# A change to a kernel

A Trainium2 kernel in Tile for eight cores. Each change is traced through the code before it is run; then its result is given, and at the end why.

## The inputs

From the reference program:

~~~python
kernel_name = 'mk_xattn_ffn_d1_seqx_r8_a8bc39'
~~~

The reference program's inputs, by name, type and shape, before any split over the cores:

~~~text
x: bfloat16 [8, 128, 256]
ctx_2048: bfloat16 [8, 128, 256]
L0_xattn_Wh: bfloat16 [2, 128, 128]
L0_xattn_wg_w: bfloat16 [256, 256]
L0_xattn_wo_w: bfloat16 [256, 256]
L0_xattn_gn_gamma: bfloat16 [256]
L0_xattn_gn_beta: bfloat16 [256]
L0_ffn_gate_w: bfloat16 [64, 256]
L0_ffn_w_gate_up: bfloat16 [64, 352, 256]
L0_ffn_w_down: bfloat16 [64, 256, 176]
L0_ffn_ws_gate_up: bfloat16 [704, 256]
L0_ffn_ws_down: bfloat16 [256, 352]
~~~

## The kernel

This version passes the check below.

~~~python
import numpy as np
import concourse.bass as bass
from concourse import mybir
BF = mybir.dt.bfloat16
F32 = mybir.dt.float32
ACTF = mybir.ActivationFunctionType
ALU = mybir.AluOpType
AX = mybir.AxisListType
CORES = ("core_a", "core_b", "hbm")
B, S, D, HD, H = 8, 128, 256, 128, 2
SL = 16
FF = 176
SLOTS = 32
def input_shard_spec():
    return {
        "x": (None, CORES, None),
        "L0_ffn_w_gate_up": (CORES, None, None),
        "L0_ffn_w_down": (CORES, None, None),
    }
def _mask_table():
    gam = 1.0 - 2.0 ** (-5.0 - np.arange(H, dtype=np.float64))
    idx = np.arange(S, dtype=np.float64)
    expo = idx[None, :] - idx[:, None]
    d = np.where(expo[None] <= 0, gam[:, None, None] ** expo[None], 0.0)
    dn = d / np.sqrt(d.sum(-1))[:, None, :] / np.sqrt(float(HD))
    m = dn.transpose(2, 0, 1)
    m = m.reshape(S, H, 8, SL).transpose(2, 0, 1, 3).reshape(8 * S, 1, H * SL)
    return np.concatenate([m, -m], axis=1).astype(np.float32)
ET = mybir.EngineType
def kernel(tc, ins, outs):
    nc = tc.nc
    with tc.sbuf_pool(name="sb", bufs=1) as sb, tc.psum_pool(name="ps", bufs=7) as ps, tc.psum_pool(name="psc", bufs=1) as psc:
        with tc.manual_schedule():
            _kernel(nc, tc, ins, outs, sb, ps, psc)
def _kernel(nc, tc, ins, outs, sb, ps, psc):
    out = outs[0]
    x_d, ctx_d = ins["x"], ins["ctx_2048"]
    wh_d, wg_d, wo_d = ins["L0_xattn_Wh"], ins["L0_xattn_wg_w"], ins["L0_xattn_wo_w"]
    gam_d, bet_d = ins["L0_xattn_gn_gamma"], ins["L0_xattn_gn_beta"]
    gate_d = ins["L0_ffn_gate_w"]
    wgu_d, wdn_d = ins["L0_ffn_w_gate_up"], ins["L0_ffn_w_down"]
    wsgu_d, wsdn_d = ins["L0_ffn_ws_gate_up"], ins["L0_ffn_ws_down"]
    mask_d = nc.inline_tensor(_mask_table(), name="decay_mask")
    V, A, P, SP = nc.vector, nc.scalar, nc.gpsimd, nc.sync
    mm = nc.tensor.matmul
    tp = nc.tensor.transpose
    def T(shape, dt, name):
        return sb.tile(shape, dt, name=name)
    def psf(name):
        return ps.tile([128, 512], F32, name=name, tag="bank")
    def psb(name):
        return ps.tile([128, 1024], BF, name=name, tag="bank")
    def cp(eng, dst, src):
        (A.copy if eng == "A" else V.tensor_copy)(dst, src)
    xall = T([128, 8, D], BF, "xall")
    rall = T([128, 8, 8], BF, "rall")
    z = T([128, 4, 2, 2, D], BF, "z")
    fin = T([128, B, D], BF, "fin")
    xs = T([128, D], BF, "xs")
    kn = T([128, B, D], BF, "kn")
    wh = T([128, H, HD], BF, "wh")
    wg = T([128, 2, D], BF, "wg")
    wo = T([128, 2, D], BF, "wo")
    gat2 = T([128, D], BF, "gat2")
    maskt = T([128, 2, H * SL], F32, "maskt")
    na = T([128, 8, D], BF, "na")
    nb = T([128, 8, D], BF, "nb")
    ncc = T([128, 8, D], BF, "ncc")
    dn = T([128, 8, 2, FF], BF, "dn")
    wsn = T([88, 8, D], BF, "wsn")
    wsd = T([128, 2, 352], BF, "wsd")
    gb = T([128, 2, 2], BF, "gb")
    ident = T([128, 128], BF, "ident")
    ones = T([128, 128], BF, "ones")
    A.dma_start(out=wh[:], in_=wh_d[:, :, :].rearrange("h d e -> d h e"))
    SP.dma_start(out=xs[:], in_=x_d[:, :, :].rearrange("b s d -> (b s) d"))
    A.dma_start(out=kn[:, 0:4], in_=ctx_d[0:4].rearrange("b t d -> t b d"))
    SP.dma_start(out=kn[:, 4:8], in_=ctx_d[4:8].rearrange("b t d -> t b d"))
    V.memset(ones[:], 1.0)
    P.affine_select(ident[:], ones[:], pattern=[[-1, 128]], compare_op=ALU.is_equal, fill=0.0, base=0, channel_multiplier=1)
    with nc.allow_non_contiguous_dma(reason="512 scalars"):
        P.dma_start(out=gb[:, 0], in_=gam_d[:].rearrange("(c p) -> p c", p=128))
        P.dma_start(out=gb[:, 1], in_=bet_d[:].rearrange("(c p) -> p c", p=128))
    V.memset(ncc[32:64], 0.0)
    pid = nc.sync.partition_id()
    SP.dma_start(out=wg[:], in_=wg_d[:, :].rearrange("(c p) n -> p c n", p=128))
    SP.dma_start(out=maskt[:], in_=mask_d[bass.ds(pid * 128, 128), :, :])
    SP.dma_start(out=wo[:], in_=wo_d[:, :].rearrange("(c p) n -> p c n", p=128))
    SP.dma_start(out=gat2[:], in_=gate_d[:, :].unsqueeze(0).to_broadcast([2, 64, D]))
    SP.dma_start(out=na[:], in_=wgu_d[:, 0:128, :].rearrange("e f h -> f e h"))
    SP.dma_start(out=nb[:], in_=wgu_d[:, FF:FF + 128, :].rearrange("e f h -> f e h"))
    SP.dma_start(out=wsn[:], in_=wsgu_d[:, :].rearrange("(c p) h -> p c h", p=88))
    SP.dma_start(out=ncc[0:48], in_=wgu_d[:, 128:FF, :].rearrange("e f h -> f e h"))
    SP.dma_start(out=ncc[64:112], in_=wgu_d[:, FF + 128:2 * FF, :].rearrange("e f h -> f e h"))
    SP.dma_start(out=dn[:], in_=wdn_d[:, :, :].rearrange("e (p t) f -> p e t f", t=2))
    SP.dma_start(out=wsd[:], in_=wsdn_d[:, :].rearrange("(p t) f -> p t f", t=2))
    lt = T([128, 128], BF, "lt")
    iot = T([128, SLOTS, 16], BF, "iot")
    zer = T([128, HD], BF, "zer")
    slot = T([128, 2], F32, "slot")
    sidx = T([128, 2], mybir.dt.int32, "sidx")
    vone = T([128, 1], BF, "vone")
    eps = T([128, 1], F32, "eps")
    dum = T([128, 1], F32, "dum")
    V.memset(vone[:], 1.0 / D)
    eps3 = T([128, 1], F32, "eps3")
    mhalf = T([128, 1], F32, "mhalf")
    ebase = T([128, 64], F32, "ebase")
    V.memset(eps[:], 1e-5)
    V.memset(eps3[:], 1e-3)
    V.memset(mhalf[:], -0.5)
    V.memset(ebase[:], float(np.e))
    V.memset(zer[:], 0.0)
    A.activation(dum[:], eps[:], ACTF.Silu)
    P.iota(sidx[:], pattern=[[0, 2]], base=0, channel_multiplier=1)
    a1s = [T([112, 512], BF, f"a1_{q}") for q in range(4)]
    gbf = T([128, 2], F32, "gbf")
    cctx = tc.collective(replica_groups=[list(range(8))], shared_outs=[xall[:], rall[:], z[:], fin[:]], sems=9)
    cc = cctx.__enter__()
    pc = psc.tile([128, 512], F32, name="p_c")
    def warm(n):
        for _ in range(n):
            mm(pc[:, 0:128], ones[:], ones[:], start=True, stop=True)
    wgt = T([128, 8, 2, 384], BF, "wgt")
    wd0 = T([128, 8, D], BF, "wd0")
    wd1 = T([112, 8, D], BF, "wd1")
    wst = T([128, 2, 8, 88], BF, "wst")
    wsdt = T([88, 4, D], BF, "wsdt")
    def p_gu(src, n, lo, c, g):
        def go(eng):
            pp = psb(f"p_gu{lo}_{c}{g}")
            for i in range(4):
                tp(pp[:, i * n:(i + 1) * n], src[0:n, 4 * g + i, c * 128:(c + 1) * 128], ident[0:n, 0:n])
            cp(eng, wgt[:, 4 * g:4 * g + 4, c, lo:lo + n], pp[:, 0:4 * n].rearrange("p (e f) -> p e f", e=4))
        return go
    def p_dn(q, k):
        def go(eng):
            pp = psb(f"p_dn{q}{k}")
            lo, n, dst = (0, 128, wd0) if k == 0 else (64, 112, wd1)
            for i in range(4):
                tp(pp[0:n, i * 128:(i + 1) * 128], dn[:, 2 * q + i // 2, i % 2, lo:lo + n], ident[:])
            cp(eng, dst[:, 2 * q:2 * q + 2], pp[0:n, 0:512].rearrange("p (e f) -> p e f", e=2))
        return go
    def p_ws(c, g):
        def go(eng):
            pp = psb(f"p_ws{c}{g}")
            for i in range(4):
                tp(pp[:, i * 88:(i + 1) * 88], wsn[:, 4 * g + i, c * 128:(c + 1) * 128], ident[0:88, 0:88])
            cp(eng, wst[:, c, 4 * g:4 * g + 4], pp[:, 0:352].rearrange("p (i f) -> p i f", i=4))
        return go
    def p_wsd(g):
        def go(eng):
            pp = psb(f"p_wsd{g}")
            for i in range(4):
                tp(pp[0:88, i * 128:(i + 1) * 128], wsd[:, i % 2, (2 * g + i // 2) * 88:(2 * g + i // 2 + 1) * 88], ident[:])
            cp(eng, wsdt[:, 2 * g:2 * g + 2], pp[0:88, 0:512].rearrange("p (i f) -> p i f", i=2))
        return go
    prep = [p_gu(na, 128, 0, c, 0) for c in range(2)]
    prep += [p_gu(nb, 128, 128, c, 0) for c in range(2)]
    prep += [p_gu(na, 128, 0, c, 1) for c in range(2)]
    prep += [p_gu(ncc, 112, 256, c, 0) for c in range(2)]
    prep += [p_ws(c, g) for g in range(2) for c in range(2)]
    prep += [p_dn(0, k) for k in range(2)]
    prep += [p_gu(nb, 128, 128, c, 1) for c in range(2)]
    prep += [p_gu(ncc, 112, 256, c, 1) for c in range(2)]
    prep += [p_wsd(g) for g in range(2)]
    prep += [p_dn(q, k) for q in range(1, 4) for k in range(2)]
    def fill(engs):
        for e in engs:
            if prep:
                prep.pop(0)(e)
    def rstd(name, src, e):
        t = T([128, 1], F32, name)
        P.tensor_tensor(t[:], src, e[:], op=ALU.add)
        P.tensor_tensor(t[:], t[:], mhalf[:], op=ALU.pow)
        return t
    def ksplit(q):
        pk = psb(f"p_kt{q}")
        for i in range(4):
            tp(pk[:, i * 128:(i + 1) * 128], kn[:, 2 * q + i // 2, (i % 2) * 128:(i % 2 + 1) * 128], ident[:])
        return pk
    kt = T([128, B, H, 128], BF, "kt")
    def kcopy(eng, q, pk):
        cp(eng, kt[:, 2 * q:2 * q + 2], pk[:, 0:512].rearrange("p (b h t) -> p b h t", b=2, h=2))
    warm(26)
    p0 = psb("p_wht")
    for h in range(H):
        tp(p0[:, h * 128:(h + 1) * 128], wh[:, h], ident[:])
    warm(4)
    wht = T([128, H, HD], BF, "wht")
    A.copy(wht[:], p0[:, 0:256].rearrange("p (h e) -> p h e", h=2))
    st = T([128, 6], F32, "ln1_st")
    V.bn_stats(st[:], xs[:])
    mv = T([128, 2], F32, "ln1_mv")
    V.bn_aggr(mv[:], st[:])
    r = rstd("ln1_r", mv[:, 1:2], eps)
    P.iota(iot[:], pattern=[[1, SLOTS], [0, 16]], base=1, channel_multiplier=0, allow_small_or_imprecise_dtypes=True)
    rs = T([128, H], F32, "rs")
    V.tensor_reduce(rs[:], wh[:], axis=AX.X, op=ALU.add)
    xn = T([128, D], BF, "xn")
    V.tensor_scalar(xn[:], xs[:], mv[:, 0:1], r[:], op0=ALU.subtract, op1=ALU.mult)
    nrs = T([128, H], F32, "nrs")
    V.tensor_single_scalar(nrs[:], rs[:], -1.0 / D, op=ALU.mult)
    p1 = psf("p_g")
    for h in range(H):
        mm(p1[:, h * 128:(h + 1) * 128], wht[:, h], wht[:, h], start=True, stop=True)
    p2 = psb("p_xt")
    for h in range(H):
        tp(p2[:, h * 128:(h + 1) * 128], xn[:, h * 128:(h + 1) * 128], ident[:])
    xt = T([128, H, 128], BF, "xt")
    V.tensor_copy(xt[:], p2[:, 0:256].rearrange("p (h e) -> p h e", h=2))
    wc = T([128, H, D], BF, "wc")
    def wcen(eng, h, g):
        eng.tensor_scalar(wc[:, h, g * HD:(g + 1) * HD], wh[:, h] if g == h else zer[:], nrs[:, h:h + 1], None, op0=ALU.add)
    wcen(P, 0, 0)
    wcen(P, 0, 1)
    P.tensor_copy(gbf[:], gb[:, 0])
    gm = T([128, H, HD], BF, "gm")
    A.copy(gm[:], p1[:, 0:256].rearrange("p (h e) -> p h e", h=2))
    pk0, pk1 = ksplit(0), ksplit(1)
    kcopy("A", 0, pk0)
    kcopy("V", 1, pk1)
    p3 = psf("p_u")
    for h in range(H):
        mm(p3[:, h * 128:(h + 1) * 128], gm[:, h], xt[:, h], start=True, stop=True)
    pk2 = ksplit(2)
    u = T([128, H, 128], BF, "u")
    V.tensor_copy(u[:], p3[:, 0:256].rearrange("p (h e) -> p h e", h=2))
    pk3 = ksplit(3)
    kcopy("A", 2, pk2)
    kcopy("V", 3, pk3)
    p7 = psf("p_w")
    for n in range(2):
        for c in range(2):
            mm(p7[:, n * 128:(n + 1) * 128], wg[:, c, n * 128:(n + 1) * 128], xt[:, c], start=(c == 0), stop=(c == 1))
    warm(3)
    p4 = psf("p_s")
    for h in range(H):
        for b in range(B):
            mm(p4[:, h * SL:(h + 1) * SL], kt[:, b, h], u[:, h, b * SL:(b + 1) * SL], start=(b == 0), stop=(b == B - 1))
    warm(5)
    wcen(V, 1, 0)
    am = T([128, 2, H * SL], F32, "am")
    V.tensor_tensor(am[:], p4[:, 0:H * SL].unsqueeze(1).to_broadcast([128, 2, H * SL]), maskt[:], op=ALU.mult)
    at = T([128, H * SL], BF, "at")
    V.scalar_tensor_tensor(at[:], am[:, 0], 1.0, am[:, 1], op0=ALU.max, op1=ALU.max)
    wr = T([128, 2, 128], BF, "wr")
    A.activation(wr[:], p7[:, 0:256].rearrange("p (n t) -> p n t", n=2), ACTF.Relu)
    wog = T([128, 2, D], BF, "wog")
    wob = T([128, 2, D], BF, "wob")
    for n in range(2):
        A.activation(wog[:, n], wo[:, n], ACTF.Copy, scale=gbf[:, n:n + 1])
    for n in range(2):
        P.tensor_scalar(wob[:, n], wo[:, n], gb[:, 1, n:n + 1], None, op0=ALU.mult)
    wcen(V, 1, 1)
    gsum = T([128, 1], F32, "gsum")
    V.tensor_reduce(gsum[:], gat2[:], axis=AX.X, op=ALU.add)
    p5 = psf("p_z")
    for h in range(H):
        for b in range(B):
            mm(p5[:, h * 128 + b * SL:h * 128 + (b + 1) * SL], kn[:, b, h * 128:(h + 1) * 128], at[:, h * SL:(h + 1) * SL], start=True, stop=True)
    zt = T([128, H, 128], BF, "zt")
    A.copy(zt[:, 1], p5[:, 128:256])
    V.tensor_copy(zt[:, 0], p5[:, 0:128])
    gmean = T([128, 1], F32, "gmean")
    V.tensor_single_scalar(gmean[:], gsum[:], 1.0 / D, op=ALU.mult)
    gcen = T([128, D], F32, "gcen")
    V.tensor_scalar(gcen[:], gat2[:], gmean[:], None, op0=ALU.subtract)
    ghl = T([128, D], BF, "ghl")
    P.tensor_copy(ghl[:], gcen[:])
    P.tensor_tensor(ghl[64:128], gcen[64:128], ghl[64:128], op=ALU.subtract)
    fill("A")
    p6 = psf("p_o")
    for n in range(2):
        for h in range(H):
            mm(p6[:, n * 128:(n + 1) * 128], wc[:, h, n * 128:(n + 1) * 128], zt[:, h], start=(h == 0), stop=(h == 1))
    p6v = p6[:, 0:256].rearrange("p (n t) -> p n t", n=2)
    yt = T([128, 2, 128], BF, "yt")
    V.tensor_tensor(yt[:], p6v, wr[:], op=ALU.mult)
    sq = T([128, 2, 128], BF, "sq")
    A.activation(sq[:], p6v, ACTF.Square)
    pr = psf("p_wb")
    for c in range(2):
        mm(pr[:, 0:D], wr[:, c], wob[:, c], start=(c == 0), stop=(c == 1))
    fill("A")
    xr = T([128, D], F32, "xr")
    V.tensor_tensor(xr[:], pr[:, 0:D], xs[:], op=ALU.add)
    p8 = psf("p_wo")
    for c in range(2):
        mm(p8[:, 0:D], yt[:, c], wog[:, c], start=(c == 0), stop=(c == 1))
    pv = psf("p_var")
    for c in range(2):
        mm(pv[:, 0:1], sq[:, c], vone[:], start=(c == 0), stop=(c == 1))
    vo = T([128, 1], F32, "gn_v")
    V.tensor_copy(vo[:], pv[:, 0:1])
    ro = rstd("gn_r", vo[:], eps3)
    pg = psb("p_gt")
    for c in range(2):
        tp(pg[:, c * 128:(c + 1) * 128], ghl[:, c * 128:(c + 1) * 128], ident[:])
    gt = T([128, 2, 2, 64], BF, "gt")
    A.copy(gt[:], pg[:, 0:256].rearrange("p (c k e) -> p c k e", c=2, k=2))
    fill("A")
    x1 = T([128, D], BF, "x1")
    V.scalar_tensor_tensor(x1[:], p8[:, 0:D], ro[:], xr[:], op0=ALU.mult, op1=ALU.add)
    px = psb("p_x1t")
    for c in range(2):
        tp(px[:, c * 128:(c + 1) * 128], x1[:, c * 128:(c + 1) * 128], ident[:])
    fill("A")
    x1t = T([128, 2, 128], BF, "x1t")
    V.tensor_copy(x1t[:], px[:, 0:256].rearrange("p (c t) -> p c t", c=2))
    st2 = T([128, 6], F32, "ln2_st")
    V.bn_stats(st2[:], x1[:])
    mv2 = T([128, 2], F32, "ln2_mv")
    V.bn_aggr(mv2[:], st2[:])
    r2 = rstd("ln2_r", mv2[:, 1:2], eps)
    P.affine_select(lt[:], ones[:], pattern=[[1, 128]], compare_op=ALU.is_gt, fill=0.0, base=0, channel_multiplier=-1)
    x2 = T([128, D], BF, "x2")
    V.tensor_scalar(x2[:], x1[:], mv2[:, 0:1], r2[:], op0=ALU.subtract, op1=ALU.mult)
    inc = cc.remote_dma_broadcast_einops(xall[:], x2[:], remote_sem=cc.sems[0], repeat="R p f -> S p R f")
    cc.wait_inc(cc.sems[0], inc, acquire=[xall[:]])
    pl = psf("p_lg")
    for c in range(2):
        for k in range(2):
            mm(pl[:, 0:64], x1t[:, c], gt[:, c, k], start=(c == 0 and k == 0), stop=(c == 1 and k == 1))
    fill("AA")
    lg = pl[:, 0:64]
    m8 = T([128, 8], F32, "m8")
    V.max(out=m8[:], in_=lg)
    msk = T([128, 64], BF, "msk")
    V.tensor_scalar(msk[:], lg, m8[:, 5:6], None, op0=ALU.is_ge)
    prk = psf("p_rk")
    mm(prk[:, 0:64], lt[:], msk[:], start=True, stop=True)
    eln = T([128, 64], F32, "eln")
    V.tensor_scalar(eln[:], lg, m8[:, 0:1], r2[:], op0=ALU.subtract, op1=ALU.mult)
    r1 = T([128, 64], BF, "r1")
    V.scalar_tensor_tensor(r1[:], prk[:, 0:64], 1.0, msk[:], op0=ALU.add, op1=ALU.mult)
    inc = cc.remote_dma_broadcast_einops(rall[:], r1[:], remote_sem=cc.sems[1], rearrange="R p (S e) -> S p R e")
    cc.wait_inc(cc.sems[1], inc, acquire=[rall[:]])
    ex = T([128, 64], F32, "ex")
    P.tensor_tensor(ex[:], ebase[:], eln[:], op=ALU.pow)
    pz = psb("p_x2t")
    for c in range(2):
        tp(pz[:, c * 128:(c + 1) * 128], x2[:, c * 128:(c + 1) * 128], ident[:])
    r1e = T([128, 8, 8, 16], BF, "r1e")
    wre = T([128, 8, 8, 16], BF, "wre")
    P.tensor_copy(r1e[:], r1[:].rearrange("p (r e) -> p e r", r=8).unsqueeze(3).to_broadcast([128, 8, 8, 16]))
    x2t = T([128, 2, 128], BF, "x2t")
    V.tensor_copy(x2t[:], pz[:, 0:256].rearrange("p (c t) -> p c t", c=2))
    fill("VAV")
    esum = T([128, 1], F32, "esum")
    V.tensor_reduce(esum[:], ex[:], axis=AX.X, op=ALU.add)
    exm = T([128, 64], F32, "exm")
    s6 = T([128, 1], F32, "s6")
    V.scalar_tensor_tensor(exm[:], ex[:], 1.0, msk[:], op0=ALU.mult, op1=ALU.mult, accum_out=s6[:])
    den = T([128, 1], F32, "den")
    V.scalar_tensor_tensor(den[:], esum[:], 1e-20, s6[:], op0=ALU.mult, op1=ALU.add)
    rden = T([128, 1], F32, "rden")
    V.reciprocal(rden[:], den[:])
    wts = T([128, 8, 8], BF, "wts")
    V.tensor_scalar(wts[:].rearrange("p e r -> p r e"), exm[:].rearrange("p (r e) -> p r e", r=8), rden[:], None, op0=ALU.mult)
    P.tensor_copy(wre[:], wts[:].unsqueeze(3).to_broadcast([128, 8, 8, 16]))
    for q in range(4):
        P.memset(a1s[q][:], 0.0)
    V.tensor_single_scalar(sidx[:], sidx[:], 15, op=ALU.bitwise_and)
    V.tensor_single_scalar(slot[:, 0:1], sidx[:, 0:1], 1.0, op=ALU.add)
    V.tensor_single_scalar(slot[:, 1:2], sidx[:, 1:2], 17.0, op=ALU.add)
    fill("AVAVA")
    pd = T([128, 4, SLOTS, 8, 2], BF, "pd")
    xd = T([128, 2, 4, 8, 2, 2, 16], BF, "xd")
    y = T([128, 4, 2, 2, D], BF, "y")
    acts = {}
    def onehot(q):
        V.tensor_tensor(pd[:, q], rall[:, :, 2 * q:2 * q + 2].unsqueeze(1).to_broadcast([128, SLOTS, 8, 2]),
                        iot[:].rearrange("p j (s e) -> p j s e", e=2), op=ALU.is_equal)
    def dispatch(q, engs):
        for c in range(2):
            pq = psf(f"p_xd{q}{c}")
            for s in range(8):
                mm(pq[:, s * 64:(s + 1) * 64], xall[:, s, c * 128:(c + 1) * 128], pd[:, q, :, s].rearrange("p j e -> p e j"), start=True, stop=True)
            cp(engs[c], xd[:, c, q].rearrange("p s e h j -> p (s e h j)"), pq[:])
    def gateup(q):
        g0, tl, u0 = psf(f"p_g0{q}"), psf(f"p_tl{q}"), psf(f"p_u0{q}")
        for dst, lo, n in ((g0, 0, 128), (tl, 256, 112), (u0, 128, 128)):
            for k in range(2):
                for c in range(2):
                    mm(dst[0:n, k * 256:(k + 1) * 256], wgt[:, 2 * q + k, c, lo:lo + n],
                       xd[:, c, q, :, k].rearrange("p s h j -> p h s j"), start=(c == 0), stop=(c == 1))
        s0 = T([128, 512], BF, f"s0_{q}")
        s1 = T([48, 512], BF, f"s1_{q}")
        a0 = T([128, 512], BF, f"a0_{q}")
        a1 = a1s[q]
        A.activation(s0[:], g0[:], ACTF.Silu)
        A.activation(s1[:], tl[0:48, :], ACTF.Silu)
        V.tensor_tensor(a1[64:112, :], tl[64:112, :], s1[:], op=ALU.mult)
        V.tensor_tensor(a0[:], u0[:], s0[:], op=ALU.mult)
        acts[q] = (a0, a1)
    def send(q, k0, k1, sem):
        inc = cc.remote_dma_broadcast_einops(z[:, q, k0:k1].rearrange("p k h d -> p (k h d)"), y[:, q, k0:k1].rearrange("p k h d -> p (k h d)"),
                                             remote_sem=sem, rearrange="R (S p) f -> S (R p) f")
        cc.wait_inc(sem, inc, acquire=[z[:, q, k0:k1]])
    def down(q, last=False):
        a0, a1 = acts[q]
        for k in range(2):
            e = 2 * q + k
            py = psf(f"p_y{e}")
            for hf in range(2):
                cols = slice(k * 256 + hf * 128, k * 256 + (hf + 1) * 128)
                mm(py[:, hf * 256:(hf + 1) * 256], a0[:, cols], wd0[:, e], start=True, stop=False)
                mm(py[:, hf * 256:(hf + 1) * 256], a1[:, cols], wd1[:, e], start=False, stop=True)
            if last:
                A.copy(y[:, q, k, 0], py[:, 0:256])
                V.tensor_copy(y[:, q, k, 1], py[:, 256:512])
                send(q, k, k + 1, cc.sems[2 + q + k])
            else:
                cp("V" if k == 0 else "A", y[:, q, k], py[:].rearrange("p (h d) -> p h d", h=2))
        if not last:
            send(q, 0, 2, cc.sems[2 + q])
    pwt = T([128, 8, 2, 128], BF, "pwt")
    def combine(q, last):
        for k in range(2):
            for hf in range(2):
                mm(pc[:, 0:D], pwt[:, 2 * q + k, hf], z[:, q, k, hf], start=False, stop=(last and k == 1 and hf == 1))
    sg, su = psf("p_sg"), psf("p_su")
    for dst, o in ((sg, 0), (su, 4)):
        for i in range(4):
            for c in range(2):
                mm(dst[0:88, i * 128:(i + 1) * 128], wst[:, c, o + i], x2t[:, c], start=(c == 0), stop=(c == 1))
    ssil = T([88, 4, 128], BF, "ssil")
    A.activation(ssil[:], sg[0:88, :].rearrange("p (i t) -> p i t", i=4), ACTF.Silu)
    sact = T([88, 4, 128], BF, "sact")
    V.tensor_tensor(sact[:], su[0:88, :].rearrange("p (i t) -> p i t", i=4), ssil[:], op=ALU.mult)
    pr1, pwv = psb("p_r1t"), psb("p_wtt")
    for e in range(8):
        tp(pr1[:, e * 128:(e + 1) * 128], r1e[:, e].rearrange("p r j -> p (r j)"), ident[:])
    r1t = T([128, 8, 128], BF, "r1t")
    wtt = T([128, 8, 128], BF, "wtt")
    po = T([128, 2, 8, 128], BF, "po")
    onehot(0)
    dispatch(0, "AV")
    for q in range(1, 4):
        onehot(q)
    dispatch(1, "AV")
    V.tensor_copy(r1t[:], pr1[:].rearrange("p (e t) -> p e t", e=8))
    gateup(0)
    for e in range(8):
        tp(pwv[:, e * 128:(e + 1) * 128], wre[:, e].rearrange("p r j -> p (r j)"), ident[:])
    A.copy(wtt[:], pwv[:].rearrange("p (e t) -> p e t", e=8))
    for hf in range(2):
        V.tensor_scalar(po[:, hf], r1t[:], slot[:, hf:hf + 1], None, op0=ALU.is_equal)
        P.tensor_tensor(pwt[:, :, hf], po[:, hf], wtt[:], op=ALU.mult)
    fill("AVAVAV")
    gateup(1)
    dispatch(2, "AA")
    fill("AV")
    for i in range(4):
        mm(pc[:, 0:D], sact[:, i], wsdt[:, i], start=(i == 0), stop=False)
    down(0)
    gateup(2)
    dispatch(3, "AA")
    fill("AVAV")
    down(1)
    gateup(3)
    down(2)
    down(3, True)
    for q in range(4):
        combine(q, q == 3)
    fo = T([128, D], BF, "fo")
    V.tensor_tensor(fo[:].rearrange("p (k t) -> p t k", t=2), pc[:, 0:D].rearrange("p (t k) -> p t k", t=2),
                    x1[:].rearrange("p (k t) -> p t k", t=2), op=ALU.add)
    for h in range(2):
        inc = cc.remote_dma_broadcast_einops(fin[:, 4 * h:4 * h + 4], fo[64 * h:64 * h + 64], remote_sem=cc.sems[7 + h],
                                             repeat="R (b s) f -> S (R s) b f", sizes={"s": SL})
        cc.wait_inc(cc.sems[7 + h], inc, acquire=[fin[:, 4 * h:4 * h + 4]])
    cctx.__exit__(None, None, None)
    for h in range(2):
        (SP, A)[h].dma_start(out=out[4 * h:4 * h + 4].rearrange("b p d -> p b d"), in_=fin[:, 4 * h:4 * h + 4])
~~~

## The check

Each version is built for the chip and then run in the instruction-level simulator with its race detector on. The run must end, and the outputs must be finite and agree with the reference within bounds. A version can fail by a data race, a semaphore race, a deadlock, NaN or inf, wrong values, a read of memory that it has not written, or a refusal by the build. The simulator fills memory that was never written with NaN and refuses most reads of bytes that still belong to an earlier tile. Tile gives a tile its slot at its first write; tiles of one tag take their slots in the order in which the code first writes them, while other ready work may be reordered; a deadlock over slots is found when the kernel is built.

## Change 1, to the kernel above

~~~diff
--- before.py
+++ after.py
@@ -104,14 +104,10 @@
     dum = T([128, 1], F32, "dum")
     V.memset(vone[:], 1.0 / D)
     eps3 = T([128, 1], F32, "eps3")
-    mhalf = T([128, 1], F32, "mhalf")
-    ebase = T([128, 64], F32, "ebase")
     V.memset(eps[:], 1e-5)
     V.memset(eps3[:], 1e-3)
-    V.memset(mhalf[:], -0.5)
-    V.memset(ebase[:], float(np.e))
     V.memset(zer[:], 0.0)
-    A.activation(dum[:], eps[:], ACTF.Silu)
+    A.activation(dum[:], eps[:], ACTF.Abs_reciprocal_sqrt)
     P.iota(sidx[:], pattern=[[0, 2]], base=0, channel_multiplier=1)
     a1s = [T([112, 512], BF, f"a1_{q}") for q in range(4)]
     gbf = T([128, 2], F32, "gbf")
@@ -171,8 +167,7 @@
                 prep.pop(0)(e)
     def rstd(name, src, e):
         t = T([128, 1], F32, name)
-        P.tensor_tensor(t[:], src, e[:], op=ALU.add)
-        P.tensor_tensor(t[:], t[:], mhalf[:], op=ALU.pow)
+        A.activation(t[:], src, ACTF.Abs_reciprocal_sqrt, bias=e[:], scale=1.0)
         return t
     def ksplit(q):
         pk = psb(f"p_kt{q}")
@@ -188,12 +183,12 @@
         tp(p0[:, h * 128:(h + 1) * 128], wh[:, h], ident[:])
     warm(4)
     wht = T([128, H, HD], BF, "wht")
-    A.copy(wht[:], p0[:, 0:256].rearrange("p (h e) -> p h e", h=2))
     st = T([128, 6], F32, "ln1_st")
     V.bn_stats(st[:], xs[:])
     mv = T([128, 2], F32, "ln1_mv")
     V.bn_aggr(mv[:], st[:])
     r = rstd("ln1_r", mv[:, 1:2], eps)
+    A.copy(wht[:], p0[:, 0:256].rearrange("p (h e) -> p h e", h=2))
     P.iota(iot[:], pattern=[[1, SLOTS], [0, 16]], base=1, channel_multiplier=0, allow_small_or_imprecise_dtypes=True)
     rs = T([128, H], F32, "rs")
     V.tensor_reduce(rs[:], wh[:], axis=AX.X, op=ALU.add)
@@ -255,13 +250,13 @@
     wcen(V, 1, 1)
     gsum = T([128, 1], F32, "gsum")
     V.tensor_reduce(gsum[:], gat2[:], axis=AX.X, op=ALU.add)
-    p5 = psf("p_z")
+    p5 = [psf(f"p_z{h}") for h in range(H)]
     for h in range(H):
         for b in range(B):
-            mm(p5[:, h * 128 + b * SL:h * 128 + (b + 1) * SL], kn[:, b, h * 128:(h + 1) * 128], at[:, h * SL:(h + 1) * SL], start=True, stop=True)
+            mm(p5[h][:, b * SL:(b + 1) * SL], kn[:, b, h * 128:(h + 1) * 128], at[:, h * SL:(h + 1) * SL], start=True, stop=True)
     zt = T([128, H, 128], BF, "zt")
-    A.copy(zt[:, 1], p5[:, 128:256])
-    V.tensor_copy(zt[:, 0], p5[:, 0:128])
+    A.copy(zt[:, 1], p5[1][:, 0:128])
+    V.tensor_copy(zt[:, 0], p5[0][:, 0:128])
     gmean = T([128, 1], F32, "gmean")
     V.tensor_single_scalar(gmean[:], gsum[:], 1.0 / D, op=ALU.mult)
     gcen = T([128, D], F32, "gcen")
@@ -270,44 +265,44 @@
     P.tensor_copy(ghl[:], gcen[:])
     P.tensor_tensor(ghl[64:128], gcen[64:128], ghl[64:128], op=ALU.subtract)
     fill("A")
-    p6 = psf("p_o")
-    for n in range(2):
-        for h in range(H):
-            mm(p6[:, n * 128:(n + 1) * 128], wc[:, h, n * 128:(n + 1) * 128], zt[:, h], start=(h == 0), stop=(h == 1))
-    p6v = p6[:, 0:256].rearrange("p (n t) -> p n t", n=2)
+    p6 = [psf(f"p_o{i}") for i in range(2)]
+    for i in range(2):
+        for n in range(2):
+            for h in range(H):
+                mm(p6[i][:, n * 128:(n + 1) * 128], wc[:, h, n * 128:(n + 1) * 128], zt[:, h], start=(h == 0), stop=(h == 1))
+    p6v = [p[:, 0:256].rearrange("p (n t) -> p n t", n=2) for p in p6]
     yt = T([128, 2, 128], BF, "yt")
-    V.tensor_tensor(yt[:], p6v, wr[:], op=ALU.mult)
+    V.tensor_tensor(yt[:], p6v[0], wr[:], op=ALU.mult)
     sq = T([128, 2, 128], BF, "sq")
-    A.activation(sq[:], p6v, ACTF.Square)
+    A.activation(sq[:], p6v[1], ACTF.Square)
     pr = psf("p_wb")
     for c in range(2):
         mm(pr[:, 0:D], wr[:, c], wob[:, c], start=(c == 0), stop=(c == 1))
-    fill("A")
     xr = T([128, D], F32, "xr")
     V.tensor_tensor(xr[:], pr[:, 0:D], xs[:], op=ALU.add)
+    warm(2)
+    pv = psf("p_var")
+    for c in range(2):
+        mm(pv[:, 0:1], sq[:, c], vone[:], start=(c == 0), stop=(c == 1))
     p8 = psf("p_wo")
     for c in range(2):
         mm(p8[:, 0:D], yt[:, c], wog[:, c], start=(c == 0), stop=(c == 1))
-    pv = psf("p_var")
-    for c in range(2):
-        mm(pv[:, 0:1], sq[:, c], vone[:], start=(c == 0), stop=(c == 1))
-    vo = T([128, 1], F32, "gn_v")
-    V.tensor_copy(vo[:], pv[:, 0:1])
-    ro = rstd("gn_r", vo[:], eps3)
+    ro = rstd("gn_r", pv[:, 0:1], eps3)
     pg = psb("p_gt")
     for c in range(2):
         tp(pg[:, c * 128:(c + 1) * 128], ghl[:, c * 128:(c + 1) * 128], ident[:])
     gt = T([128, 2, 2, 64], BF, "gt")
-    A.copy(gt[:], pg[:, 0:256].rearrange("p (c k e) -> p c k e", c=2, k=2))
     fill("A")
+    warm(4)
     x1 = T([128, D], BF, "x1")
     V.scalar_tensor_tensor(x1[:], p8[:, 0:D], ro[:], xr[:], op0=ALU.mult, op1=ALU.add)
     px = psb("p_x1t")
     for c in range(2):
         tp(px[:, c * 128:(c + 1) * 128], x1[:, c * 128:(c + 1) * 128], ident[:])
-    fill("A")
+    A.copy(gt[:], pg[:, 0:256].rearrange("p (c k e) -> p c k e", c=2, k=2))
     x1t = T([128, 2, 128], BF, "x1t")
-    V.tensor_copy(x1t[:], px[:, 0:256].rearrange("p (c t) -> p c t", c=2))
+    A.copy(x1t[:], px[:, 0:256].rearrange("p (c t) -> p c t", c=2))
+    warm(4)
     st2 = T([128, 6], F32, "ln2_st")
     V.bn_stats(st2[:], x1[:])
     mv2 = T([128, 2], F32, "ln2_mv")
@@ -322,7 +317,7 @@
     for c in range(2):
         for k in range(2):
             mm(pl[:, 0:64], x1t[:, c], gt[:, c, k], start=(c == 0 and k == 0), stop=(c == 1 and k == 1))
-    fill("AA")
+    fill("AV")
     lg = pl[:, 0:64]
     m8 = T([128, 8], F32, "m8")
     V.max(out=m8[:], in_=lg)
@@ -337,7 +332,9 @@
     inc = cc.remote_dma_broadcast_einops(rall[:], r1[:], remote_sem=cc.sems[1], rearrange="R p (S e) -> S p R e")
     cc.wait_inc(cc.sems[1], inc, acquire=[rall[:]])
     ex = T([128, 64], F32, "ex")
-    P.tensor_tensor(ex[:], ebase[:], eln[:], op=ALU.pow)
+    esum = T([128, 1], F32, "esum")
+    A.activation(ex[:], eln[:], ACTF.Exp, accum_out=esum[:])
+    A.activation(dum[:], esum[:], ACTF.Silu)
     pz = psb("p_x2t")
     for c in range(2):
         tp(pz[:, c * 128:(c + 1) * 128], x2[:, c * 128:(c + 1) * 128], ident[:])
@@ -346,9 +343,7 @@
     P.tensor_copy(r1e[:], r1[:].rearrange("p (r e) -> p e r", r=8).unsqueeze(3).to_broadcast([128, 8, 8, 16]))
     x2t = T([128, 2, 128], BF, "x2t")
     V.tensor_copy(x2t[:], pz[:, 0:256].rearrange("p (c t) -> p c t", c=2))
-    fill("VAV")
-    esum = T([128, 1], F32, "esum")
-    V.tensor_reduce(esum[:], ex[:], axis=AX.X, op=ALU.add)
+    fill("VVV")
     exm = T([128, 64], F32, "exm")
     s6 = T([128, 1], F32, "s6")
     V.scalar_tensor_tensor(exm[:], ex[:], 1.0, msk[:], op0=ALU.mult, op1=ALU.mult, accum_out=s6[:])
@@ -402,17 +397,18 @@
         a0, a1 = acts[q]
         for k in range(2):
             e = 2 * q + k
-            py = psf(f"p_y{e}")
+            py = [psf(f"p_y{e}{i}") for i in range(2 if last else 1)]
             for hf in range(2):
                 cols = slice(k * 256 + hf * 128, k * 256 + (hf + 1) * 128)
-                mm(py[:, hf * 256:(hf + 1) * 256], a0[:, cols], wd0[:, e], start=True, stop=False)
-                mm(py[:, hf * 256:(hf + 1) * 256], a1[:, cols], wd1[:, e], start=False, stop=True)
+                o = py[1][:, 0:256] if last and hf else py[0][:, hf * 256:(hf + 1) * 256]
+                mm(o, a0[:, cols], wd0[:, e], start=True, stop=False)
+                mm(o, a1[:, cols], wd1[:, e], start=False, stop=True)
             if last:
-                A.copy(y[:, q, k, 0], py[:, 0:256])
-                V.tensor_copy(y[:, q, k, 1], py[:, 256:512])
+                A.copy(y[:, q, k, 0], py[0][:, 0:256])
+                V.tensor_copy(y[:, q, k, 1], py[1][:, 0:256])
                 send(q, k, k + 1, cc.sems[2 + q + k])
             else:
-                cp("V" if k == 0 else "A", y[:, q, k], py[:].rearrange("p (h d) -> p h d", h=2))
+                cp("V" if k == 0 else "A", y[:, q, k], py[0][:].rearrange("p (h d) -> p h d", h=2))
         if not last:
             send(q, 0, 2, cc.sems[2 + q])
     pwt = T([128, 8, 2, 128], BF, "pwt")
~~~

### Trace

1. The hunks, in order.
   - Setup: `mhalf`, `ebase` and their memsets go; the `dum` warm-up activation becomes `Abs_reciprocal_sqrt`.
   - `rstd`: two Pool instructions become one ScalarE activation with `bias=e[:]`.
   - `A.copy(wht[:], ...)` moves behind `rstd("ln1_r", ...)`.
   - `p5` becomes two "bank" tiles, `p_z0` and `p_z1`.
   - `p6` becomes `p_o0` and `p_o1`, each computed in full. A `fill("A")` after `p_wb` goes. `warm(2)` is added and `p_var` moves before `p_wo`. `vo` goes. The `gt` copy moves behind `p_x1t`, two `warm(4)` are added, the `fill("A")` after `px` goes, and the `x1t` copy moves to ScalarE.
   - `fill("AA")` becomes `fill("AV")`.
   - `ex` becomes a ScalarE `Exp` with `accum_out=esum[:]`, followed by a `Silu` on `dum`.
   - `fill("VAV")` becomes `fill("VVV")`, and the `esum` reduce goes.
   - `down`: for `last`, `py` is two tiles.

2. Removed names. `mhalf` was used only in `rstd`, and `ebase` only in the old `ex` line; both uses are gone. `vo` was read only by `rstd("gn_r", vo[:], eps3)`, which now takes `pv[:, 0:1]`. `esum` is created before its activation, and the later `V.scalar_tensor_tensor(den[:], esum[:], ...)` finds it written by the accumulator output. No name dangles.

3. Operands of the new activations. `mv[:, 1:2]` is F32 in SBUF, `pv[:, 0:1]` is F32 in PSUM, and the bias is a `[128, 1]` F32 tile. The Trainium skill states that an ACTIVATE computes func(scale*in + bias) and that ScalarE reads PSUM. It warns about `Rsqrt` accuracy but does not say anything of `Abs_reciprocal_sqrt`. Variances are nonnegative and eps is positive, so the result is finite. The `Exp` input is `(lg - max) * r2`, at most 0, so `ex` lies in [0, 1].

4. Does moving `A.copy(wht)` block anything in a cycle? On ScalarE `rstd` now precedes it and waits for `bn_aggr`, which waits only for the `xs` DMA. PE's `p_g` waits for `wht`; VectorE does not wait for `p_g` before `bn_aggr`. No cycle.

5. Bank slots, seven in the pool. First writes run: `p_wht`, `p_g`, `p_xt`, `p_kt0`, `p_kt1`, `p_u`, `p_kt2`, `p_kt3`, `p_w`, `p_s`, `p_z0`, `p_z1`, one fill, `p_o0`, `p_o1`, `p_wb`, `p_var`, `p_wo`, `p_gt`, one fill, `p_x1t`, `p_lg`. The late `gt` copy keeps `p_gt` alive across one fill and `p_x1t`. Its predecessors are freed by `xr`, `ro` and `x1`. At `p_x1t` the live set is at most `p_wo`, `p_gt`, the fill and itself, well under seven. `p_lg` needs `gt` and `x1t`, both issued on ScalarE after `px`, whose inputs need `ro`, earlier on ScalarE. No cycle here.

6. The added `warm` calls write `pc[:, 0:128]` in the separate `psc` bank. The first meaningful write to `pc` is the shared-expert matmul with `start=(i == 0)`, later on PE, so its start clears the written bits of that bank. The warm values do not survive.

7. `down(3, True)`: for k=0, `py` has two tiles; hf=0 writes `py[0][:, 0:256]`, hf=1 writes `py[1][:, 0:256]`, and the copies read those same ranges. For q below 3, `py[0][:, hf*256:(hf+1)*256]` is the old range. Ranges agree.

8. Two `fill("A")` calls were removed. Does every `prep` entry still run? Entries: `na` g0 2, `nb` g0 2, `na` g1 2, `ncc` g0 2 (8), `p_ws` 4 (12), `p_dn(0, k)` 2 (14), `nb` g1 2 (16), `ncc` g1 2 (18), `p_wsd` 2 (20), `p_dn` for q=1..3 6 (26). Total 26.

9. Fill letters before the change: A, A, A, A, AA, VAV, AVAVA, AVAVAV, AV, AVAV = 1+1+1+1+2+3+5+6+2+4 = 26, an exact drain. After: A (before `p_o`), A (after `p_gt`), AV, VVV, AVAVA, AVAVAV, AV, AVAV = 1+1+2+3+5+6+2+4 = 24. `AA` to `AV` and `VAV` to `VVV` keep their lengths, so nothing compensates.

10. Early consumers under the shifted schedule. Before `sg`, 1+1+2+3+5 = 12 entries have run, which includes all `p_ws`, so `wst` is complete. `AVAVAV` runs 13 to 18: `p_dn(0, ·)`, `nb` g1, `ncc` g1. `AV` runs 19 and 20, `p_wsd`, before the `wsdt` matmuls. `AVAV` runs 21 to 24: `p_dn(1, ·)` and `p_dn(2, ·)`. So `gateup(0..3)` and `down(0..2)` find their weights.

11. Entries 25 and 26 are `p_dn(3, 0)` and `p_dn(3, 1)`. They alone execute `cp(eng, dst[:, 2 * q:2 * q + 2], ...)` for q=3, writing `wd0[:, 6:8]` and `wd1[:, 6:8]`. Is there another writer or a final drain? `wd0` and `wd1` have no memset and no DMA, and `prep` is popped only in `fill`, whose last call is `fill("AVAV")`. None exists.

12. The reader: `down(3, True)` with k=0 has e=6 and issues `mm(o, a0[:, cols], wd0[:, e], start=True, stop=False)`, then the `wd1[:, e]` one; k=1 uses e=7. These are reads of bytes that nothing wrote. The fill there is NaN, which would go on into `y[:, 3]`, `z`, `pc` and `fo`.

13. Weighing. The renamed tiles, slots and ScalarE moves close. The dropped fills are certain on every schedule and on all cores: the first offending event is the e=6 matmul reading never-written `wd0`. The forecast is a read of unwritten memory; a report as NaN is the alternative face of the same fault.

Verdict before the run: it reads memory that it has not written, or goes out of bounds (chance of passing: 3 in 100).

### Result

The version read memory that it had not written, or went out of bounds.

~~~text
concourse.bass_interp.WorkerFailure: Worker process crashed during simulation: 1 (exit code 1), 2 (exit code 1), 3 (exit code 1), 4 (exit code 1), 5 (exit code 1), 6 (exit code 1), 7 (exit code 1), 8 (exit code 1)
Worker 1 raised RuntimeError: Attempt to read data for sbuf tensor wd0_172 (id: 41) accessed memory that's uninitialized
(The other workers' errors are in this exception's `raised`, and on stderr.)
~~~

## Trying a fix

Steps 8, 9, 11 and 12 found this fault: `wd0` in the message is the tile whose columns 6:8 entries 25 and 26 leave unwritten, 24 letters against 26. Two letters are owed; the last `fill` supplies them before `down(3, True)` and leaves both dropped calls dropped.

~~~diff
--- before.py
+++ after.py
@@ -454,5 +454,5 @@
     gateup(2)
     dispatch(3, "AA")
-    fill("AVAV")
+    fill("AVAVAV")
     down(1)
     gateup(3)
~~~

The letters now total 1+1+2+3+5+6+2+6 = 26, so `p_dn(3, 0)` and `p_dn(3, 1)` write `wd0[:, 6:8]` and `wd1[:, 6:8]` before the e=6 matmul. Earlier entries keep their places. The two extra "bank" tiles are each released by their own copy, which waits for nothing later, so seven slots should suffice. What remains is a fault hidden so far behind the crash, such as values from `Abs_reciprocal_sqrt`; that seems unlikely. Chance of passing: 90 in 100.

The patched version passed the check.

The pass confirms that two more letters in the last `fill` write what the e=6 and e=7 matmuls read; the patched version was not run on a chip. The patch cures the fault and gives up no part of the change: both dropped calls stay dropped. Eight more transposes and two copies now stand ahead of `down(1)`. By the same count `fill("AVAVA")` could take the letters instead.

## Why change 1 failed

The closures in `prep` run only when `fill` pops them, one for each letter, and `if prep` guards only against an empty list. Python therefore raises nothing when entries are left over. Before the change the letters equalled the entries exactly, with none to spare, and that alone protected these weights. The rule is from the code and the message. A chip would be harmed too (not run): experts 6 and 7 would be multiplied by whatever bytes lie there, not their down weights.

The trace in hindsight. The forecast was right. Steps 8, 9, 11 and 12 decided it, and they hold. Recounted, the sums 26, 24, 12, 18, 20 and 24 hold. The result settles the two faces left open in step 13: the simulator stopped at the read, before NaN reached an output. The failing run was built and got as far as that read, which agrees with steps 4 and 5; it compared no output, so it did not test the values in steps 3, 6 and 7 against the reference. The patched version keeps the lines that steps 3 to 7 examine, and its pass agrees with them in the simulator only. That pass also showed no second fault behind the first.

To carry over. When a change removes or shortens calls that drain a build-time list of deferred work, recount the list against all remaining drains, find which buffer slices the undrained tail alone writes, and check that each entry still runs before the first reader of what it writes.
